# A change to a kernel

A Trainium2 kernel in raw Bass. Each change is traced through the code before it is run; then its result is given, and at the end why.

## The inputs

From the reference program:

~~~python
kernel_name = 'mk_adj_ffn_d2_adj_r2_071bc0'
~~~

The reference program's inputs, by name, type and shape:

~~~text
x: float32 [128, 128, 128]
adj: float32 [128, 128]
L0_gnn_w1_loop: float32 [128, 128]
L0_gnn_w1_neigh: float32 [128, 128]
L0_gnn_b1: float32 [128]
L0_gnn_w2_loop: float32 [128, 128]
L0_gnn_w2_neigh: float32 [128, 128]
L0_gnn_b2: float32 [128]
L0_ffn_U_i: float32 [128, 128]
L0_ffn_V_i: float32 [128, 128]
L0_ffn_b_i: float32 [128]
L0_ffn_U_f: float32 [128, 128]
L0_ffn_V_f: float32 [128, 128]
L0_ffn_b_f: float32 [128]
L0_ffn_U_c: float32 [128, 128]
L0_ffn_V_c: float32 [128, 128]
L0_ffn_b_c: float32 [128]
L0_ffn_U_o: float32 [128, 128]
L0_ffn_V_o: float32 [128, 128]
L0_ffn_b_o: float32 [128]
L1_gnn_Wc: float32 [128, 128]
L1_gnn_bc: float32 [128]
L1_gnn_g1: float32 [128]
L1_gnn_be1: float32 [128]
L1_gnn_Wq: float32 [128, 128]
L1_gnn_Wk: float32 [128, 128]
L1_gnn_Wv: float32 [128, 128]
L1_gnn_Wo: float32 [128, 128]
L1_gnn_bo: float32 [128]
L1_gnn_g2: float32 [128]
L1_gnn_be2: float32 [128]
L1_gnn_W1: float32 [128, 256]
L1_gnn_b1: float32 [256]
L1_gnn_W2: float32 [256, 128]
L1_gnn_b2: float32 [128]
L1_gnn_g3: float32 [128]
L1_gnn_be3: float32 [128]
L1_ffn_Wr: float32 [128, 8]
L1_ffn_W1s: float32 [128, 512]
L1_ffn_b1s: float32 [512]
L1_ffn_W2s: float32 [512, 128]
L1_ffn_b2s: float32 [128]
L1_ffn_W1p: float32 [8, 128, 512]
L1_ffn_b1p: float32 [8, 512]
L1_ffn_W2p: float32 [8, 512, 128]
L1_ffn_b2p: float32 [8, 128]
~~~

## The kernel

This version passes the check below. Parts that the changes do not touch are left out, as marked.

~~~python
from contextlib import ExitStack
import concourse.bass as bass
from concourse import mybir
P = 128
G = 4
BANK = G * P
SLOTS = 2
HEADS = 4
HD = P // HEADS
# ... lines 10 to 21 stand in the diff
def build(nc, t):
    B, N, D = t["x"].shape
    assert B == N == D == P
    J = B // (G * SLOTS)
    ctx = ExitStack()
    with ctx:
        def sb(name, shape, dt=F32):
            return ctx.enter_context(nc.sbuf_tensor(name, shape, dt))
        sems = {}
        def sem(name, *which):
            key = "_".join([name, *map(str, which)])
            if key not in sems:
                sems[key] = ctx.enter_context(nc.semaphore(key))
            return sems[key]
        psum = ctx.enter_context(nc.psum_tensor("psum", [P, 8, BANK], F32))
# ... lines 37 to 40 left out
        def nth(n, per_pass, k):
            return n * per_pass + (k + 1 - per_pass)
# ... lines 43 to 49 stand in the diff
            "a_cols_psum": ("a_xt_psum", "a_h1t_psum", "a_z2_psum", "a_h2t_psum", "a_x1t_psum"),
            "a_cols": ("a_xt", "a_h1t", "a_z2", "a_h2t", "a_x1t"),
            "c_cols_psum": ("c_xp_psum", "c_x1t_psum", "c_ot_psum", "c_x2t_psum", "c_x4t_psum"),
# ... lines 53 to 62 stand in the diff
        def at(step, s, n):
            name, per_pass, k = PLACE[step]
            return sem(name, s), nth(n, per_pass, k) + AHEAD.get(name, 0)
# ... lines 66 to 68 left out
        def bank(s, k):
            return psum[:, 4 * s + k, :]
        def squares(ap):
            return ap.rearrange("p (b f) -> p b f", b=G)
# ... lines 73 to 79 stand in the diff
        W = {}
# ... lines 81 to 88 left out
        up_w = sb("up_w", [P, 1 + EXPERTS, FF])
        down_w = sb("down_w", [P, 1 + EXPERTS, FC, P])
        up_b = sb("up_b", [P, 1 + EXPERTS, FC])
        down_b = sb("down_b", [EXPERTS + 1, P])
        col_b = sb("col_b", [P, 8])
        gate_b = sb("gate_b", [P, 3])
# ... lines 95 to 97 left out
        def row(name):
            return row_b[:, ROWS.index("L1_gnn_" + name), :].unsqueeze(1).to_broadcast([P, G, P])
# ... lines 100 to 136 stand in the diff
            sp.dma_start(adj[:], t["adj"]).then_inc(sem("adj_loaded"), 16)
            for name in ("L0_gnn_w1_loop", "L0_gnn_w1_neigh", "L0_gnn_w2_loop", "L0_gnn_w2_neigh"):
                sp.dma_start(W[name][:], t[name]).then_inc(sem("l0_loaded"), 16)
            for k, name in enumerate(("L0_gnn_b1", "L0_gnn_b2")):
                sp.dma_start(col_b[:, k:k + 1], t[name].unsqueeze(1)).then_inc(sem("l0_loaded"), 16)
            with sp.Fori(0, J) as j:
                batch = early(sp, *((j * SLOTS + s) * G for s in range(SLOTS)))
                stored, normed = early(sp, 16 * j + 1, norm("a2", "normed", 0, j + 1)[1])
                for s in range(SLOTS):
                    sp.wait_ge(sem("x1_stored", s), stored)
# ... lines 147 to 149 left out
                    sp.dma_start(x1_dram[:, bass.ds(batch[s], G), :], squares(tile(s, 0))).then_inc(sem("x1_stored", s), 16)
            for s in range(SLOTS):
                sp.wait_ge(sem("x1_stored", s), 16 * J + 1)
            with sp.Fori(0, J) as j:
                batch = early(sp, *((j * SLOTS + s) * G for s in range(SLOTS)))
                added, done = early(sp, at("c_x3", 0, j)[1], j + 2)
                for s in range(SLOTS):
                    sp.wait_ge(rises("c_x3", s), added)
# ... lines 158 to 166 stand in the diff
            nc.gpsimd.memset(ones[:], 1.0)
# ... lines 168 to 173 left out
            nc.gpsimd.iota(expert_no[:], pattern=[[0, G], [1, EXPERTS]], base=0, channel_multiplier=0,
                           allow_small_or_imprecise_dtypes=True)
# ... lines 176 to 182 stand in the diff
            nc.gpsimd.tensor_copy(ident_h[:], ident[:]).then_inc(sem("consts"), 1)
            def inverse_deviation(tag, s, n):
                pool.wait_ge(*norm(tag, "moments", s, n))
                nc.gpsimd.tensor_tensor(rstd[:, s, :], moments[:, s, :, 1], eps_tile[:], ALU.add).then_inc(norm(tag, "var", s, n)[0], 1)
                pool.wait_ge(*norm(tag, "var", s, n))
                nc.gpsimd.tensor_tensor(rstd[:, s, :], rstd[:, s, :], half_neg[:], ALU.pow).then_inc(norm(tag, "rstd", s, n)[0], 1)
# ... lines 189 to 194 stand in the diff
                        inverse_deviation(tag, s, j + 1)
# ... lines 196 to 214 left out
            with pool.Fori(0, J) as j:
                n = j + 1
# ... lines 217 to 223 stand in the diff
                        inverse_deviation(tag, s, n)
# ... lines 225 to 229 left out
                    vector_sum("c_x2_b2", s, n, at("c_x2n", s, n), tile(s, 3), tile(s, 5), row("b2"))
# ... lines 231 to 236 stand in the diff
            def carry_wait():
                V.tensor_copy(waiting[:], ones[:, 0:1])
            def layer_norm(tag, s, n, src, dst):
                for b in range(G):
                    last = V.bn_stats(stats[:, s, b, :], squares(src)[:, b, :])
                last.then_inc(norm(tag, "stats", s, n)[0], 1)
                dve.wait_ge(*norm(tag, "stats", s, n))
                carry_wait()
                for b in range(G):
                    last = V.bn_aggr(moments[:, s, b, :], stats[:, s, b, :])
                last.then_inc(norm(tag, "moments", s, n)[0], 1)
# ... lines 248 to 254 stand in the diff
                dve.wait_ge(*norm(tag, "normed", s, n))
                V.tensor_tensor(squares(ap), squares(ap), row(gain), ALU.mult).then_inc(rises(tag + "_gained", s), 1)
# ... lines 257 to 347 left out
            V.tensor_scalar(row_any[:], bank(0, 0)[:, 0:P], HD ** -0.5, None, ALU.mult).then_inc(sem("row_any"), 1)
            dve.wait_ge(sem("row_any"), 1)
# ... lines 350 to 368 stand in the diff
                return psum[:, 4 * s:4 * s + HEADS, :].rearrange("p h (b m) -> p (h b) m", b=G)
            with dve.Fori(0, J) as j:
# ... lines 371 to 426 left out
                for s in range(SLOTS):
# ... lines 428 to 431 left out
                    layer_norm("c4", s, n, tile(s, 1), None)
                for s in range(SLOTS):
# ... lines 434 to 454 stand in the diff
                    last.then_inc(rises("d_top", s), 1)
                    dve.wait_ge(*at("d_top", s, n))
                    carry_wait()
                    for b in range(G):
                        last = V.max_index(best_idx[:, s, b, :], R[3][:, b, :], R[2][:, b, :])
                    last.then_inc(rises("d_idx", s), 1)
                    V.tensor_tensor(R[0][:, :, 0], R[3][:, :, 0], R[3][:, :, 1], ALU.add).then_inc(rises("d_den", s), 1)
# ... lines 462 to 492 stand in the diff
# ... lines 493 to 498 left out
            with act.Fori(0, J) as j:
# ... lines 500 to 512 left out
                for s in range(SLOTS):
                    act.wait_ge(*at("a_x1t_psum", s, n))
                    b0 = (j * SLOTS + s) * G
                    A.copy(states[:, 1:, bass.ds(b0, G)].rearrange("p n b -> p b n"), squares(bank(s, 3))).then_inc(rises("a_x1t", s), 1)
            act.wait_ge(sem("gates_scaled"), 1)
# ... lines 518 to 530 stand in the diff
                for s in range(SLOTS):
                    act.wait_ge(*at("c_xp_psum", s, n))
                    A.copy(tile(s, 2), bank(s, 1)).then_inc(rises("c_xp", s), 1)
# ... lines 534 to 539 left out
                for s in range(SLOTS):
                    act.wait_ge(sem("c_sub", s), n)
                    A.activation(tile(s, 7, HEADS), tile(s, 7, HEADS), ACT.Exp).then_inc(sem("c_exp", s), 1)
# ... lines 543 to 549 stand in the diff
                for s in range(SLOTS):
                    act.wait_ge(*at("c_x2t_psum", s, n))
                    A.copy(tile(s, 2), bank(s, 0)).then_inc(rises("c_x2t", s), 1)
# ... lines 553 to 556 left out
                for s in range(SLOTS):
                    act.wait_ge(*at("c_x4t_psum", s, n))
# ... lines 559 to 573 stand in the diff
            def transposes(s, src, k, done, rows=P):
                for b in range(G):
                    last = T.transpose(squares(bank(s, k))[:rows, b, :], src[:, b, :], ident[:])
                last.then_inc(done, 1)
            def by_square(s, k, left, right, done, start=True, stop=True):
                for b in range(G):
                    last = T.matmul(squares(bank(s, k))[:, b, :], left[:, b, :], right, start=start and b == 0,
# ... lines 581 to 636 left out
            def input_part(now, k):
                for g in range(3):
                    T.matmul(gate_bank(k, g), gate_u[:, g, :], states[:, now, :], start=(g != 1), stop=False, skip_group_check=True)
            def state_part(now, k):
# ... lines 641 to 659 stand in the diff
            pe.wait_ge(sem("mask"), 1)
            pe.wait_ge(sem("recurrence_done"), 1)
            def scores(s):
# ... lines 663 to 665 left out
                for b in range(G):
                    for h in range(HEADS):
                        rows = slice(h * HD, (h + 1) * HD)
                        last = T.matmul(squares(bank(s, h))[:, b, :], tile(s, 4)[rows, b * P:(b + 1) * P],
                                        tile(s, 5)[rows, b * P:(b + 1) * P], start=False, stop=True, skip_group_check=True)
                last.then_inc(sem("c_s_psum", s), 1)
# ... lines 672 to 678 stand in the diff
            with pe.Fori(0, J) as j:
# ... lines 680 to 686 stand in the diff
# ... lines 687 to 707 left out
                            pe.wait_ge(sem("c_pt", s), nth(n, HEADS, h - 2))
# ... lines 709 to 727 left out
                for s in range(SLOTS):
                    for b in range(G):
                        for k in range(2):
                            if b == 0:
                                pe.wait_ge(sem("c_up", s), nth(n, 2, k))
                            last = T.matmul(squares(bank(s, 0))[:, b, :], squares(tile(s, 7 + k))[:, b, :], w2_gnn[:, k, :],
                                            start=(b == 0 and k == 0), stop=(k == 1), skip_group_check=True)
# ... lines 735 to 774 stand in the diff
# ... lines 775 to 778 left out
def kernel(**inputs):
# ... lines 780 to 784 left out
    arrays, tensors = {}, {}
    for name in _IN:
# ... lines 787 to 793 stand in the diff
~~~

## The check

Each version is built for the chip and then run in the instruction-level simulator with its race detector on. The run must end, and the outputs must be finite and agree with the reference within bounds. A version can fail by a data race, a semaphore race, a deadlock, NaN or inf, wrong values, a read of memory that it has not written, or a refusal by the build. The simulator fills memory that was never written with NaN and refuses most reads of bytes that still belong to an earlier tile. The race detector takes semaphore waits and drains, with what follows from them, as order. Queue order serves between TensorE's matmuls and transposes, except in the row-tile case below; on another engine it does not order a compute instruction's write after an earlier compute instruction's read, whatever the distance. It also counts as data races, when nothing orders them, two engines on one PSUM bank and 32-partition quadrant, reads included; two matmuls from different row tiles of one tiling mode into one bank and quadrant; and two Pool instructions in which different Q7 cores both read or both write the same 16 partitions, the cores being counted from each operand's start partition. A wait on an engine's compute instruction covers its earlier compute instructions. Most reads of SBUF or PSUM bytes last written under another tensor's name are refused, padding included.

## Change 1, to the kernel above

~~~diff
--- before.py
+++ after.py
@@ -10,12 +10,21 @@
 EXPERTS = 8
 FF = 512
 FC = FF // P
+TOP = 2
+ROW = P + 4
+TILE = 512
+SUB = TILE // P
+TOKENS = P * P
+REGION = TOKENS + TILE
+TILES = (TOP * TOKENS + EXPERTS * (TILE - 1)) // TILE
+TILES += TILES % 2
 SQUARINGS = 28
 EPS = 1e-5
 L1_LOADS = 16 * (7 + 1 + 1 + 1 + 1 + EXPERTS + 2 + 2 + 2 + 9)
 F32 = mybir.dt.float32
 BF16 = mybir.dt.bfloat16
 U32 = mybir.dt.uint32
+I32 = mybir.dt.int32
 ALU = mybir.AluOpType
 ACT = mybir.ActivationFunctionType
 AX = mybir.AxisListType
@@ -43,7 +52,9 @@
         SHARED = {
             "a_rows_psum": ("a_z1_psum", "a_h1_psum", "a_h2_psum"),
             "a_rows": ("a_z1", "a_h1", "a_x_half"),
-            "r_parts": ("r_hc", "r_ic"),
+            "r_cells": ("r_hc", "r_ic", "r_cell", "r_state"),
+            "r_z_psum": ("r_zic_psum", "r_zo_psum"),
+            "r_tanhs": ("r_gates", "r_out_gate", "r_tanh"),
             "c_rows_psum": ("c_hs_psum", "c_h_psum", "c_wo_psum", "c_ff_psum"),
             "c_qkv_psum": ("c_q_psum", "c_k_psum", "c_v_psum"),
             "c_sums": ("c_x1_bo", "c_x2_b2"),
@@ -53,10 +64,17 @@
             "c_cols": ("c_xp", "c_x1t", "c_ot", "c_x2t", "c_x4t"),
             "c_rows": ("c_x2", "c_h", "c_res2", "c_res3", "c_x3"),
             "c_gains": ("c2_gained", "c2_shifted", "c3_gained", "c_x2n", "c4_gained", "c4_shifted"),
-            "d_route": ("d_max", "d_sub", "d_top", "d_idx", "d_den", "d_inv", "d_w", "d_idxf", "d_eq0", "d_part0",
-                        "d_eq1", "d_part1"),
+            "d_psum": ("d_logits_psum", "d_places_psum", "d_maskt_psum", "d_down_psum"),
+            "d_act": ("d_exp", "d_maskt"),
+            "d_route": ("d_max", "d_sub", "d_top", "d_idx", "d_den", "d_inv", "d_w", "d_idxf", "d_eq0", "d_eq1",
+                        "d_chosen", "d_part0", "d_part1", "d_mask", "d_place", "d_prod0", "d_prod1",
+                        "d_slot0", "d_slot1", "d_slots"),
+            "m_psum": ("m_xt_psum", "m_up0_psum", "m_up1_psum", "m_up2_psum", "m_up3_psum", "m_down_psum"),
+            "m_act": ("m_xt", "m_h0", "m_h1", "m_h2", "m_h3"),
+            "m_weights": ("m_is_first", "m_diff", "m_part", "m_weight"),
         }
-        AHEAD = {"a_cols": 1, "c_rows": 1, "y_done": 1, "x1_stored": 1, "out_stored": 1}
+        AHEAD = {"a_cols": 1, "c_rows": 1, "y_done": 1, "x1_stored": 1, "out_stored": 1, "rows_free": 1,
+                 "m_psum": 1, "m_y": 1, "m_free": 1}
         PLACE = {step: (name, len(steps), k) for name, steps in SHARED.items() for k, step in enumerate(steps)}
         def rises(step, s):
             return sem(PLACE[step][0], s)
@@ -73,7 +91,7 @@
         def attended(s, half):
             return bank(s, 2 + half)[:, 0:2 * HEADS * (HD + 1)].rearrange("p (b h d) -> p b h d", b=2, h=HEADS)
         states = sb("states", [P, N + 1, B])
-        room = sb("room", [P, SLOTS, 17, BANK])
+        room = sb("room", [P, SLOTS, 16, BANK])
         v_ones = sb("v_ones", [P, SLOTS, G, HEADS, HD + 1])
         def tile(s, k, n=1):
             return room[:, s, k:k + n, :].rearrange("p a f -> p (a f)")
@@ -100,37 +118,43 @@
         adj = sb("adj", [P, P])
         adj_t = sb("adj_t", [P, P])
         lap_t = sb("lap_t", [P, P])
-        sym = sb("sym", [P, P])
-        power = sb("power", [P, P])
         ident = sb("ident", [P, P])
         ident_h = sb("ident_h", [P, P], BF16)
         ones = sb("ones", [P, P])
         mask_add = sb("mask_add", [P, HEADS, P], BF16)
         row_any = sb("row_any", [P, P])
-        tmp = sb("tmp", [P, P])
-        tmp2 = sb("tmp2", [P, P])
         sc = sb("sc", [P, 16])
         expert_no = sb("expert_no", [P, G, EXPERTS])
         half_neg = sb("half_neg", [P, G])
         eps_tile = sb("eps_tile", [P, G])
-        starts = sb("starts", [P, 16])
+        starts = sb("starts", [P, 32])
         waiting = sb("waiting", [P, 1])
-        cell = sb("cell", [P, B])
-        state_cell = sb("state_cell", [P, B])
-        in_cand = sb("in_cand", [P, B])
-        gates = sb("gates", [P, 2, 3, B])
-        cell_tanh = sb("cell_tanh", [P, B])
+        sym, power, tmp, tmp2 = (tile(1, 12)[:, k * P:(k + 1) * P] for k in range(4))
+        cell, state_cell, in_cand, cell_tanh = (tile(0, 12)[:, k * B:(k + 1) * B] for k in range(4))
+        gates = tile(0, 13, 2)[:, 0:6 * B].rearrange("p (k g b) -> p k g b", k=2, g=3)
         stats = sb("stats", [P, SLOTS, G, 6])
         moments = sb("moments", [P, SLOTS, G, 2])
         rstd = sb("rstd", [P, SLOTS, G])
         top = sb("top", [P, SLOTS, HEADS * G])
         inv_sum = sb("inv_sum", [P, SLOTS, 2, 2, HEADS])
-        router = sb("router", [P, SLOTS, 8, G, EXPERTS])
+        router = sb("router", [P, SLOTS, 12, G, EXPERTS])
         best_idx = sb("best_idx", [P, SLOTS, G, 8], U32)
+        routed = sb("routed", [P, SLOTS, G, ROW])
+        padding = sb("padding", [P, ROW])
+        token_no = sb("token_no", [P, B], I32)
+        before = sb("before", [P, P])
+        region_at = sb("region_at", [P, EXPERTS])
+        next_row = sb("next_row", [P, EXPERTS])
+        row_idx = sb("row_idx", [P, SLOTS, G, TOP], U32)
+        row_weight = sb("row_weight", [P, SLOTS, 4, SUB])
+        tile_at = sb("tile_at", [P, TILES], I32)
+        tile_expert = sb("tile_expert", [P, TILES], I32)
+        next_row_i = sb("next_row_i", [P, EXPERTS], I32)
         mask_t = sb("mask_t", [EXPERTS + 1, SLOTS, BANK])
         x1_dram = nc.dram_tensor("x1_scratch", [N, B, D], F32, kind="Internal").ap()
         x_rows = t["x"].rearrange("b n d -> n b d")
-        out_rows = t["out"].rearrange("b n d -> n b d")
+        out_rows = t["out"][0:TOKENS, :].rearrange("(b n) d -> n b d", n=N)
+        routed_dram = nc.dram_tensor("routed_rows", [EXPERTS * REGION + TILE, ROW], F32, kind="Internal").ap()
         block = ctx.enter_context(nc.Block())
         @block.sync
         def _(sp):
@@ -158,9 +182,26 @@
                     sp.dma_start(squares(tile(s, 0)), x1_dram[:, bass.ds(batch[s], G), :]).then_inc(sem("c_x1_in", s), 16)
                 for s in range(SLOTS):
                     sp.wait_ge(sem("y_done", s), done)
-                    sp.dma_start(out_rows[:, bass.ds(batch[s], G), :], squares(tile(s, 12))).then_inc(sem("out_stored", s), 16)
+                    sp.dma_start(out_rows[:, bass.ds(batch[s], G), :], squares(tile(s, 11))).then_inc(sem("out_stored", s), 16)
+            sp.dma_start(t["out"][TOKENS:, :], padding[:, 0:P]).then_inc(sem("padded"), 16)
+            for s in range(SLOTS):
+                sp.wait_ge(sem("scattered", s), 16 * G * TOP * J)
+            sp.wait_ge(sem("tables"), 1)
+            padding_tile = padding[:].unsqueeze(1).to_broadcast([P, SUB, ROW])
+            for e in range(EXPERTS + 1):
+                at_row = EXPERTS * REGION if e == EXPERTS else sp.value_load(
+                    next_row_i[0:1, e:e + 1], min_val=e * REGION, max_val=e * REGION + TOKENS)
+                sp.dma_start(routed_dram[bass.ds(at_row, TILE), :].rearrange("(a p) d -> p a d", p=P),
+                             padding_tile).then_inc(sem("padded"), 16)
+            sp.wait_ge(sem("padded"), 16 * (EXPERTS + 2))
             for s in range(SLOTS):
                 sp.wait_ge(sem("out_stored", s), 16 * J + 1)
+            with sp.Fori(0, TILES // SLOTS) as j:
+                for s in range(SLOTS):
+                    at_row = sp.value_load(tile_at[0:1, bass.ds(j * SLOTS + s, 1)], min_val=0, max_val=EXPERTS * REGION)
+                    sp.wait_ge(sem("m_free", s), j + 1)
+                    sp.dma_start(routed[:, s, :, :], routed_dram[bass.ds(at_row, TILE), :].rearrange(
+                        "(a p) d -> p a d", p=P)).then_inc(sem("m_rows_in", s), 16)
         @block.gpsimd
         def _(pool):
             nc.gpsimd.memset(ident[:], 0.0).then_inc(sem("p_zero"), 1)
@@ -176,7 +217,16 @@
             for k, name in enumerate(AHEAD):
                 for s in range(SLOTS):
                     nc.gpsimd.memset(starts[:, SLOTS * k + s:SLOTS * k + s + 1], 0.0).then_inc(sem(name, s), 1)
-            pool.wait_ge(sem("p_zero"), 1)
+            nc.gpsimd.memset(padding[:], 0.0).then_inc(sem("p_zero"), 1)
+            nc.gpsimd.iota(token_no[:], pattern=[[P, B]], base=0, channel_multiplier=1)
+            nc.gpsimd.iota(region_at[:], pattern=[[REGION, EXPERTS]], base=0, channel_multiplier=0,
+                           allow_small_or_imprecise_dtypes=True)
+            nc.gpsimd.iota(next_row[:], pattern=[[REGION, EXPERTS]], base=0, channel_multiplier=0,
+                           allow_small_or_imprecise_dtypes=True).then_inc(sem("d_counted"), 1)
+            pool.wait_ge(sem("p_zero"), 2)
+            nc.gpsimd.iota(padding[:, ROW - 1:ROW].bitcast(I32), pattern=[[0, 1]], base=TOKENS, channel_multiplier=1)
+            nc.gpsimd.affine_select(out=before[:], in_=ones[:], compare_op=ALU.is_gt, fill=0.0, base=0,
+                                    pattern=[[1, P]], channel_multiplier=-1)
             nc.gpsimd.affine_select(out=ident[:], in_=ident[:], compare_op=ALU.not_equal, fill=1.0, base=0,
                                     pattern=[[-1, P]], channel_multiplier=1).then_inc(sem("ident"), 1)
             pool.wait_ge(sem("ident"), 1)
@@ -189,6 +239,8 @@
             def vector_sum(tag, s, n, ready, out, a, b):
                 pool.wait_ge(*ready)
                 nc.gpsimd.tensor_tensor(squares(out), squares(a), b, ALU.add).then_inc(rises(tag, s), 1)
+            def carry_wait_pool(k):
+                return nc.gpsimd.tensor_tensor(starts[:, k:k + 1], ones[:, 0:1], ones[:, 0:1], ALU.mult)
             with pool.Fori(0, J) as j:
                 for tag in ("a1", "a2"):
                     for s in range(SLOTS):
@@ -217,7 +269,7 @@
                 for s in range(SLOTS):
                     pool.wait_ge(sem("y_done", s), n)
                     b0 = (j * SLOTS + s) * G
-                    nc.gpsimd.tensor_copy(squares(tile(s, 11)),
+                    nc.gpsimd.tensor_copy(squares(tile(s, 6)),
                                           states[:, 1:, bass.ds(b0, G)].rearrange("p n b -> p b n")).then_inc(sem("c_hs", s), 1)
                 for tag in ("c1", "c2"):
                     for s in range(SLOTS):
@@ -231,6 +283,36 @@
                 for tag in ("c4", "c5"):
                     for s in range(SLOTS):
                         inverse_deviation(tag, s, n)
+                for s in range(SLOTS):
+                    pool.wait_ge(*at("d_slots", s, n))
+                    carry_wait_pool(24 + s)
+                    for b in range(G):
+                        for k in range(TOP):
+                            pool.indirect_dma_start(
+                                routed_dram, bass.IndirectOffsetOnAxis(ap=row_idx[:, s, b, k:k + 1], axis=0),
+                                routed[:, s, b, :], None).then_inc(sem("scattered", s), 16)
+                for s in range(SLOTS):
+                    pool.wait_ge(sem("scattered", s), 16 * G * TOP * n)
+                    carry_wait_pool(26 + s).then_inc(sem("rows_free", s), 1)
+            for s in range(SLOTS):
+                pool.wait_ge(sem("y_done", s), J + 1)
+            nc.gpsimd.iota(tile(0, 3)[:, 0:EXPERTS * (TOKENS // TILE)], pattern=[[0, EXPERTS], [TILE, TOKENS // TILE]],
+                           base=0, channel_multiplier=0, allow_small_or_imprecise_dtypes=True)
+            nc.gpsimd.iota(tile(0, 9)[:, 0:TILES], pattern=[[1, TILES]], base=0, channel_multiplier=0,
+                           allow_small_or_imprecise_dtypes=True).then_inc(sem("table_consts"), 1)
+            pool.wait_ge(sem("padded"), 16 * (EXPERTS + 2))
+            for s in range(SLOTS):
+                pool.wait_ge(sem("out_stored", s), 16 * J + 1)
+            with pool.Fori(0, TILES // SLOTS) as j:
+                for s in range(SLOTS):
+                    pool.wait_ge(sem("m_y", s), j + 2)
+                    carry_wait_pool(28 + s)
+                    for a in range(SUB):
+                        pool.indirect_dma_start(
+                            t["out"], bass.IndirectOffsetOnAxis(ap=routed[:, s, a, ROW - 1:ROW].bitcast(U32), axis=0),
+                            squares(tile(s, 11))[:, a, :], None, compute_op=ALU.add).then_inc(sem("m_added", s), 16)
+                    pool.wait_ge(sem("m_added", s), 16 * SUB * (j + 1))
+                    carry_wait_pool(30 + s).then_inc(sem("m_free", s), 1)
         @block.vector
         def _(dve):
             V = nc.vector
@@ -248,7 +330,7 @@
             def normalize(tag, s, n, src, dst):
                 dve.wait_ge(*norm(tag, "rstd", s, n))
                 for b in range(G):
-                    last = V.tensor_scalar(squares(dst)[:, b, :], squares(src)[:, b, :], moments[:, s, b, 0:1],
+                    last = V.tensor_scalar((dst if len(dst.shape) == 3 else squares(dst))[:, b, :], squares(src)[:, b, :], moments[:, s, b, 0:1],
                                            rstd[:, s, b:b + 1], ALU.subtract, ALU.mult)
                 last.then_inc(norm(tag, "normed", s, n)[0], 1)
             def gain_and_shift(tag, s, n, ap, gain, shift):
@@ -350,19 +432,19 @@
             def recur(pair, n, k):
                 now = pair * 2 + k
                 V.scalar_tensor_tensor(state_cell[:], states[:, now, :], 0.5, cell[:], ALU.mult, ALU.mult).then_inc(rises("r_hc", k), 1)
-                dve.wait_ge(sem("r_gates", k), n)
+                dve.wait_ge(*at("r_gates", k, n))
                 V.scalar_tensor_tensor(in_cand[:], gates[:, k, 0, :], 1.0, gates[:, k, 1, :], ALU.add, ALU.mult).then_inc(rises("r_ic", k), 1)
                 dve.wait_ge(*at("r_ic", k, n))
                 dve.wait_ge(*at("r_hc", k, n))
-                V.tensor_tensor(cell[:], state_cell[:], in_cand[:], ALU.add).then_inc(sem("r_cell", k), 1)
-                dve.wait_ge(sem("r_cell", k), n)
-                dve.wait_ge(sem("r_tanh", k), n)
-                V.scalar_tensor_tensor(states[:, now + 1, :], gates[:, k, 2, :], 1.0, cell_tanh[:], ALU.add, ALU.mult).then_inc(sem("r_state", k), 1)
-                dve.wait_ge(sem("r_state", k), n)
+                V.tensor_tensor(cell[:], state_cell[:], in_cand[:], ALU.add).then_inc(rises("r_cell", k), 1)
+                dve.wait_ge(*at("r_cell", k, n))
+                dve.wait_ge(*at("r_tanh", k, n))
+                V.scalar_tensor_tensor(states[:, now + 1, :], gates[:, k, 2, :], 1.0, cell_tanh[:], ALU.add, ALU.mult).then_inc(rises("r_state", k), 1)
+                dve.wait_ge(*at("r_state", k, n))
             with dve.Fori(0, N // 2) as pair:
                 for k in range(2):
                     recur(pair, pair + 1, k)
-            dve.wait_ge(sem("r_state", 1), N // 2)
+            dve.wait_ge(*at("r_state", 1, N // 2))
             V.tensor_copy(sc[:, 12:13], ones[:, 0:1]).then_inc(sem("recurrence_done"), 1)
             dve.wait_ge(sem("l1_loaded"), L1_LOADS)
             def scores_of(s):
@@ -434,21 +516,22 @@
                     normalize("c4", s, n, tile(s, 1), tile(s, 1))
                     gain_and_shift("c4", s, n, tile(s, 1), "g3", "be3")
                     dve.wait_ge(sem("out_stored", s), 16 * j + 1)
-                    V.tensor_tensor(tile(s, 12), tile(s, 0), tile(s, 1), ALU.add).then_inc(rises("c_x3", s), 1)
+                    V.tensor_tensor(tile(s, 11), tile(s, 0), tile(s, 1), ALU.add).then_inc(rises("c_x3", s), 1)
                     dve.wait_ge(*at("c_x3", s, n))
-                    layer_norm("c5", s, n, tile(s, 12), None)
-                for s in range(SLOTS):
-                    normalize("c5", s, n, tile(s, 12), tile(s, 1))
+                    layer_norm("c5", s, n, tile(s, 11), None)
+                for s in range(SLOTS):
+                    dve.wait_ge(sem("rows_free", s), n)
+                    normalize("c5", s, n, tile(s, 11), routed[:, s, :, 0:P])
                 for s in range(SLOTS):
                     logits = bank(s, 0)[:, 0:G * EXPERTS].rearrange("p (b e) -> p b e", b=G)
-                    R = [router[:, s, k] for k in range(7)]
-                    dve.wait_ge(sem("d_logits_psum", s), n)
+                    R = [router[:, s, k] for k in range(12)]
+                    dve.wait_ge(*at("d_logits_psum", s, n))
                     V.tensor_reduce(R[0][:, :, 0], logits, AX.X, ALU.max).then_inc(rises("d_max", s), 1)
                     dve.wait_ge(*at("d_max", s, n))
                     V.tensor_tensor(R[1], logits, R[0][:, :, 0:1].to_broadcast([P, G, EXPERTS]), ALU.subtract).then_inc(rises("d_sub", s), 1)
                 for s in range(SLOTS):
-                    R = [router[:, s, k] for k in range(7)]
-                    dve.wait_ge(sem("d_exp", s), n)
+                    R = [router[:, s, k] for k in range(12)]
+                    dve.wait_ge(*at("d_exp", s, n))
                     carry_wait()
                     for b in range(G):
                         last = V.max(R[3][:, b, :], R[2][:, b, :])
@@ -462,31 +545,98 @@
                     dve.wait_ge(*at("d_den", s, n))
                     V.reciprocal(R[0][:, :, 1], R[0][:, :, 0]).then_inc(rises("d_inv", s), 1)
                     dve.wait_ge(*at("d_inv", s, n))
-                    V.tensor_tensor(R[0][:, :, 2:4], R[3][:, :, 0:2], R[0][:, :, 1:2].to_broadcast([P, G, 2]), ALU.mult).then_inc(rises("d_w", s), 1)
+                    V.tensor_tensor(routed[:, s, :, P:P + TOP], R[3][:, :, 0:2], R[0][:, :, 1:2].to_broadcast([P, G, 2]), ALU.mult).then_inc(rises("d_w", s), 1)
                     dve.wait_ge(*at("d_idx", s, n))
                     V.tensor_copy(R[0][:, :, 4:6], best_idx[:, s, :, 0:2]).then_inc(rises("d_idxf", s), 1)
                     dve.wait_ge(*at("d_w", s, n))
                     dve.wait_ge(*at("d_idxf", s, n))
-                    for k in range(2):
-                        V.tensor_tensor(R[4 + k], expert_no[:], R[0][:, :, 4 + k:5 + k].to_broadcast([P, G, EXPERTS]), ALU.is_equal).then_inc(rises(f"d_eq{k}", s), 1)
-                        dve.wait_ge(*at(f"d_eq{k}", s, n))
-                        V.tensor_tensor(R[4 + k], R[4 + k], R[0][:, :, 2 + k:3 + k].to_broadcast([P, G, EXPERTS]), ALU.mult).then_inc(rises(f"d_part{k}", s), 1)
-                        dve.wait_ge(*at(f"d_part{k}", s, n))
-                    V.tensor_tensor(R[6], R[4], R[5], ALU.add).then_inc(sem("d_mask", s), 1)
-                    dve.wait_ge(sem("d_mask", s), n)
-                for e in range(1 + EXPERTS):
-                    for s in range(SLOTS):
-                        y = tile(s, 12)
-                        dve.wait_ge(sem("d_down_psum", s), nth(n, 1 + EXPERTS, e))
-                        if e == 0:
-                            V.tensor_tensor(y, y, bank(s, 2), ALU.add).then_inc(sem("d_y", s), 1)
-                            dve.wait_ge(sem("d_y", s), nth(n, EXPERTS, e))
-                            continue
-                        dve.wait_ge(sem("d_y", s), nth(n, EXPERTS, e - 1))
-                        for b in range(G):
-                            last = V.scalar_tensor_tensor(squares(y)[:, b, :], squares(bank(s, 2 + e % 2))[:, b, :],
-                                                          router[:, s, 6, b, e - 1:e], squares(y)[:, b, :], ALU.mult, ALU.add)
-                        last.then_inc(sem("d_y", s) if e < EXPERTS else sem("y_done", s), 1)
+                    for k in range(TOP):
+                        V.tensor_tensor(R[4 + k], expert_no[:], R[0][:, :, 4 + k:5 + k].to_broadcast([P, G, EXPERTS]),
+                                        ALU.is_equal).then_inc(rises(f"d_eq{k}", s), 1)
+                    dve.wait_ge(*at("d_eq1", s, n))
+                    V.tensor_tensor(R[8], R[4], R[5], ALU.add).then_inc(rises("d_chosen", s), 1)
+                    for k in range(TOP):
+                        V.tensor_tensor(R[10 + k], R[4 + k], routed[:, s, :, P + k:P + k + 1].to_broadcast([P, G, EXPERTS]),
+                                        ALU.mult).then_inc(rises(f"d_part{k}", s), 1)
+                    V.tensor_copy(routed[:, s, :, P + 2], best_idx[:, s, :, 0])
+                    V.tensor_copy(routed[:, s, :, P + 3].bitcast(I32), token_no[:, bass.ds((j * SLOTS + s) * G, G)])
+                    dve.wait_ge(*at("d_part1", s, n))
+                    V.tensor_tensor(R[6], R[10], R[11], ALU.add).then_inc(rises("d_mask", s), 1)
+                for s in range(SLOTS):
+                    R = [router[:, s, k] for k in range(12)]
+                    dve.wait_ge(*at("d_places_psum", s, n))
+                    dve.wait_ge(sem("d_counted"), j * SLOTS + s + 1)
+                    V.tensor_tensor(R[9], bank(s, 0)[:, 0:G * EXPERTS].rearrange("p (b e) -> p b e", b=G),
+                                    next_row[:].unsqueeze(1).to_broadcast([P, G, EXPERTS]), ALU.add).then_inc(rises("d_place", s), 1)
+                    dve.wait_ge(*at("d_place", s, n))
+                    V.tensor_tensor(next_row[:], next_row[:], bank(s, 0)[:, G * EXPERTS:(G + 1) * EXPERTS],
+                                    ALU.add).then_inc(sem("d_counted"), 1)
+                    for k in range(TOP):
+                        V.tensor_tensor(R[10 + k], R[4 + k], R[9], ALU.mult).then_inc(rises(f"d_prod{k}", s), 1)
+                    for k in range(TOP):
+                        dve.wait_ge(*at(f"d_prod{k}", s, n))
+                        V.tensor_reduce(R[0][:, :, 6 + k], R[10 + k], AX.X, ALU.add).then_inc(rises(f"d_slot{k}", s), 1)
+                    dve.wait_ge(*at("d_slot1", s, n))
+                    V.tensor_copy(row_idx[:, s, :, :], R[0][:, :, 6:8]).then_inc(rises("d_slots", s), 1)
+                for s in range(SLOTS):
+                    dve.wait_ge(*at("d_down_psum", s, n))
+                    V.tensor_tensor(tile(s, 11), tile(s, 11), bank(s, 2), ALU.add).then_inc(sem("y_done", s), 1)
+            dve.wait_ge(sem("d_counted"), J * SLOTS + 1)
+            wide = lambda s, k: tile(s, k, 2)[:, 0:TILES * EXPERTS].rearrange("p (i e) -> p i e", e=EXPERTS)
+            steps, ge, part = tile(0, 3)[:, 0:EXPERTS * (TOKENS // TILE)], wide(0, 5), wide(0, 7)
+            tile_no, cells = tile(0, 9)[:, 0:TILES], tile(0, 10)
+            count, tiles_of, upto = (cells[:, 8 * k:8 * k + EXPERTS] for k in range(3))
+            expert_f, first_f, within, live, at_f = (cells[:, 32 + TILES * k:32 + TILES * (k + 1)] for k in range(5))
+            made = [0]
+            def then(op):
+                op.then_inc(sem("table_step"), 1)
+                made[0] += 1
+                dve.wait_ge(sem("table_step"), made[0])
+            dve.wait_ge(sem("table_consts"), 1)
+            then(V.tensor_tensor(count, next_row[:], region_at[:], ALU.subtract))
+            then(V.tensor_tensor(steps.rearrange("p (e m) -> p e m", e=EXPERTS), count.unsqueeze(2).to_broadcast(
+                [P, EXPERTS, TOKENS // TILE]), steps.rearrange("p (e m) -> p e m", e=EXPERTS), ALU.is_gt))
+            then(V.tensor_reduce(tiles_of, steps.rearrange("p (e m) -> p e m", e=EXPERTS), AX.X, ALU.add))
+            then(V.tensor_copy(upto, tiles_of))
+            for e in range(1, EXPERTS):
+                then(V.tensor_tensor(upto[:, e:e + 1], upto[:, e - 1:e], tiles_of[:, e:e + 1], ALU.add))
+            then(V.tensor_tensor(ge, tile_no.unsqueeze(2).to_broadcast([P, TILES, EXPERTS]),
+                                 upto.unsqueeze(1).to_broadcast([P, TILES, EXPERTS]), ALU.is_ge))
+            then(V.tensor_reduce(expert_f, ge, AX.X, ALU.add))
+            then(V.tensor_tensor(part, ge, tiles_of.unsqueeze(1).to_broadcast([P, TILES, EXPERTS]), ALU.mult))
+            then(V.tensor_reduce(first_f, part, AX.X, ALU.add))
+            then(V.tensor_tensor(within, tile_no, first_f, ALU.subtract))
+            then(V.tensor_scalar(live, expert_f, EXPERTS - 0.5, float(TILE), ALU.is_lt, ALU.mult))
+            then(V.tensor_tensor(within, within, live, ALU.mult))
+            then(V.tensor_scalar(at_f, expert_f, float(REGION), None, ALU.mult))
+            then(V.tensor_tensor(at_f, at_f, within, ALU.add))
+            then(V.tensor_scalar(expert_f, expert_f, EXPERTS - 1.0, None, ALU.min))
+            then(V.tensor_copy(tile_at[:], at_f))
+            then(V.tensor_copy(tile_expert[:], expert_f))
+            V.tensor_copy(next_row_i[:], next_row[:]).then_inc(sem("tables"), 1)
+            dve.wait_ge(sem("tables"), 1)
+            with dve.Fori(0, TILES // SLOTS) as j:
+                n = j + 1
+                for s in range(SLOTS):
+                    e = dve.value_load(tile_expert[0:1, bass.ds(j * SLOTS + s, 1)], min_val=0, max_val=EXPERTS - 1)
+                    dve.wait_ge(*at("m_down_psum", s, j))
+                    V.tensor_copy(tile(s, 5), up_w[:, bass.ds(e + 1, 1), :].rearrange("p a f -> p (a f)"))
+                    V.tensor_copy(tile(s, 7)[:, 0:FC], up_b[:, bass.ds(e + 1, 1), :].rearrange("p a f -> p (a f)"))
+                    V.tensor_copy(tile(s, 6), down_w[:, bass.ds(e + 1, 1), :, :].rearrange("p a c d -> p (a c d)")).then_inc(sem("m_staged", s), 1)
+                    first, diff, part_w, weight = (row_weight[:, s, k, :] for k in range(4))
+                    dve.wait_ge(sem("m_rows_in", s), 16 * n)
+                    V.tensor_scalar(first, routed[:, s, :, P + 2], expert_no[:, 0, bass.ds(e, 1)], None, ALU.is_equal).then_inc(rises("m_is_first", s), 1)
+                    V.tensor_tensor(diff, routed[:, s, :, P], routed[:, s, :, P + 1], ALU.subtract).then_inc(rises("m_diff", s), 1)
+                    dve.wait_ge(*at("m_diff", s, n))
+                    V.tensor_tensor(part_w, first, diff, ALU.mult).then_inc(rises("m_part", s), 1)
+                    dve.wait_ge(*at("m_part", s, n))
+                    V.tensor_tensor(weight, part_w, routed[:, s, :, P + 1], ALU.add).then_inc(rises("m_weight", s), 1)
+                for s in range(SLOTS):
+                    dve.wait_ge(*at("m_weight", s, n))
+                    dve.wait_ge(sem("m_free", s), n)
+                    dve.wait_ge(*at("m_down_psum", s, n))
+                    V.tensor_tensor(squares(tile(s, 11)), squares(bank(s, 1)),
+                                    row_weight[:, s, 3, :].unsqueeze(2).to_broadcast([P, SUB, P]), ALU.mult).then_inc(sem("m_y", s), 1)
         @block.scalar
         def _(act):
             A = nc.scalar
@@ -518,13 +668,13 @@
             with act.Fori(0, N // 2) as pair:
                 for k in range(2):
                     n = pair + 1
-                    act.wait_ge(sem("r_zic_psum", k), n)
+                    act.wait_ge(*at("r_zic_psum", k, n))
                     A.activation(gates[:, k, 0, :], psum[:, 2 * k, 0:B], ACT.Tanh, bias=gate_b[:, 0:1])
-                    A.activation(gates[:, k, 1, :], psum[:, 2 * k, B:2 * B], ACT.Tanh, bias=gate_b[:, 1:2]).then_inc(sem("r_gates", k), 1)
-                    act.wait_ge(sem("r_zo_psum", k), n)
-                    A.activation(gates[:, k, 2, :], psum[:, 2 * k + 1, 0:B], ACT.Tanh, bias=gate_b[:, 2:3]).then_inc(sem("r_out_gate", k), 1)
-                    act.wait_ge(sem("r_cell", k), n)
-                    A.activation(cell_tanh[:], cell[:], ACT.Tanh, scale=0.5).then_inc(sem("r_tanh", k), 1)
+                    A.activation(gates[:, k, 1, :], psum[:, 2 * k, B:2 * B], ACT.Tanh, bias=gate_b[:, 1:2]).then_inc(rises("r_gates", k), 1)
+                    act.wait_ge(*at("r_zo_psum", k, n))
+                    A.activation(gates[:, k, 2, :], psum[:, 2 * k + 1, 0:B], ACT.Tanh, bias=gate_b[:, 2:3]).then_inc(rises("r_out_gate", k), 1)
+                    act.wait_ge(*at("r_cell", k, n))
+                    A.activation(cell_tanh[:], cell[:], ACT.Tanh, scale=0.5).then_inc(rises("r_tanh", k), 1)
             act.wait_ge(sem("l1_loaded"), L1_LOADS)
             with act.Fori(0, J) as j:
                 n = j + 1
@@ -543,7 +693,7 @@
                 for h in range(HEADS):
                     for s in range(SLOTS):
                         act.wait_ge(sem("c_pt_psum", s), nth(n, HEADS, h))
-                        A.copy(tile(s, 13 + h), bank(s, h % 2)).then_inc(sem("c_pt", s), 1)
+                        A.copy(tile(s, 12 + h), bank(s, h % 2)).then_inc(sem("c_pt", s), 1)
                 for s in range(SLOTS):
                     act.wait_ge(*at("c_ot_psum", s, n))
                     A.copy(tile(s, 2), bank(s, 0)).then_inc(rises("c_ot", s), 1)
@@ -559,15 +709,23 @@
                     A.copy(tile(s, 2), bank(s, 1)).then_inc(rises("c_x4t", s), 1)
                 for s in range(SLOTS):
                     act.wait_ge(*at("d_sub", s, n))
-                    A.activation(router[:, s, 2], router[:, s, 1], ACT.Exp).then_inc(sem("d_exp", s), 1)
-                for s in range(SLOTS):
-                    act.wait_ge(sem("d_maskt_psum", s), n)
-                    A.copy(mask_t[0:EXPERTS, s, :], bank(s, 1)[0:EXPERTS, :]).then_inc(sem("d_maskt", s), 1)
-                for e in range(1 + EXPERTS):
+                    A.activation(router[:, s, 2], router[:, s, 1], ACT.Exp).then_inc(rises("d_exp", s), 1)
+                for s in range(SLOTS):
+                    act.wait_ge(*at("d_maskt_psum", s, n))
+                    A.copy(mask_t[0:EXPERTS, s, :], bank(s, 1)[0:EXPERTS, :]).then_inc(rises("d_maskt", s), 1)
+                for c in range(FC):
+                    for s in range(SLOTS):
+                        act.wait_ge(sem("d_up_psum", s), nth(n, FC, c))
+                        A.activation(tile(s, 12 + c), bank(s, c % 2), ACT.Gelu, bias=up_b[:, 0, c:c + 1]).then_inc(sem("d_up", s), 1)
+            with act.Fori(0, TILES // SLOTS) as j:
+                n = j + 1
+                for s in range(SLOTS):
+                    act.wait_ge(*at("m_xt_psum", s, n))
+                    A.copy(tile(s, 2), bank(s, 0)).then_inc(rises("m_xt", s), 1)
+                for s in range(SLOTS):
                     for c in range(FC):
-                        for s in range(SLOTS):
-                            act.wait_ge(sem("d_up_psum", s), nth(n, FC * (1 + EXPERTS), FC * e + c))
-                            A.activation(tile(s, 13 + c), bank(s, c % 2), ACT.Gelu, bias=up_b[:, e, c:c + 1]).then_inc(sem("d_up", s), 1)
+                        act.wait_ge(*at(f"m_up{c}_psum", s, n))
+                        A.activation(tile(s, 12 + c), bank(s, (1 + c) % 4), ACT.Gelu, bias=tile(s, 7)[:, c:c + 1]).then_inc(rises(f"m_h{c}", s), 1)
         @block.tensor
         def _(pe):
             T = nc.tensor
@@ -641,19 +799,19 @@
                 for g in range(3):
                     last = T.matmul(gate_bank(k, g), gate_v[:, g, :], states[:, now, :], start=False, stop=True, skip_group_check=True)
                     if g == 1:
-                        last.then_inc(sem("r_zic_psum", k), 1)
-                last.then_inc(sem("r_zo_psum", k), 1)
+                        last.then_inc(rises("r_zic_psum", k), 1)
+                last.then_inc(rises("r_zo_psum", k), 1)
             input_part(1, 0)
             state_part(0, 0)
             input_part(2, 1)
             with pe.Fori(0, N // 2 - 1) as pair:
-                pe.wait_ge(sem("r_state", 0), pair + 1)
+                pe.wait_ge(*at("r_state", 0, pair + 1))
                 state_part(pair * 2 + 1, 1)
                 input_part(pair * 2 + 3, 0)
-                pe.wait_ge(sem("r_state", 1), pair + 1)
+                pe.wait_ge(*at("r_state", 1, pair + 1))
                 state_part(pair * 2 + 2, 0)
                 input_part(pair * 2 + 4, 1)
-            pe.wait_ge(sem("r_state", 0), N // 2)
+            pe.wait_ge(*at("r_state", 0, N // 2))
             state_part(N - 1, 1)
             pe.wait_ge(sem("l1_loaded"), L1_LOADS)
             pe.wait_ge(sem("lap_t"), 1)
@@ -672,7 +830,7 @@
             def weighted_values(s, n, h):
                 pe.wait_ge(sem("c_pt", s), nth(n, HEADS, h))
                 for b in range(G):
-                    last = T.matmul(attended(s, b // 2)[:, b % 2, h, :], squares(tile(s, 13 + h))[:, b, :],
+                    last = T.matmul(attended(s, b // 2)[:, b % 2, h, :], squares(tile(s, 12 + h))[:, b, :],
                                     v_ones[:, s, b, h, :], start=(h == 0 and b % 2 == 0), stop=True, skip_group_check=True)
                 if h == HEADS - 1:
                     last.then_inc(sem("c_o_psum", s), 1)
@@ -680,7 +838,7 @@
                 n = j + 1
                 for s in range(SLOTS):
                     pe.wait_ge(sem("c_hs", s), n)
-                    transposes(s, squares(tile(s, 11)), 0, rises("c_hs_psum", s))
+                    transposes(s, squares(tile(s, 6)), 0, rises("c_hs_psum", s))
                 for s in range(SLOTS):
                     pe.wait_ge(*norm("c1", "normed", s, n))
                     by_square(s, 1, squares(tile(s, 1)), lap_t[:], rises("c_xp_psum", s))
@@ -735,40 +893,69 @@
                     last.then_inc(rises("c_ff_psum", s), 1)
                 for s in range(SLOTS):
                     pe.wait_ge(*norm("c5", "normed", s, n))
-                    transposes(s, squares(tile(s, 1)), 1, rises("c_x4t_psum", s))
+                    transposes(s, routed[:, s, :, 0:P], 1, rises("c_x4t_psum", s))
                 for s in range(SLOTS):
                     pe.wait_ge(*at("c_x4t", s, n))
                     for b in range(G):
                         last = T.matmul(bank(s, 0)[:, b * EXPERTS:(b + 1) * EXPERTS], squares(tile(s, 2))[:, b, :],
                                         W["L1_ffn_Wr"][:], start=(b == 0), stop=True, skip_group_check=True)
-                    last.then_inc(sem("d_logits_psum", s), 1)
-                for s in range(SLOTS):
-                    pe.wait_ge(sem("d_mask", s), n)
+                    last.then_inc(rises("d_logits_psum", s), 1)
+                for s in range(SLOTS):
+                    pe.wait_ge(*at("d_chosen", s, n))
+                    chosen = router[:, s, 8]
+                    places = bank(s, 0)[:, 0:(G + 1) * EXPERTS].rearrange("p (b e) -> p b e", b=G + 1)
+                    T.matmul(bank(s, 0)[:, 0:G * EXPERTS], before[:], chosen.rearrange("p b e -> p (b e)"), start=True, stop=False, skip_group_check=True)
+                    for b in range(G):
+                        last = T.matmul(places[:, b + 1:, :], ones[:], chosen[:, b:b + 1, :].to_broadcast([P, G - b, EXPERTS]),
+                                        start=False, stop=(b == G - 1), skip_group_check=True)
+                    last.then_inc(rises("d_places_psum", s), 1)
+                for s in range(SLOTS):
+                    pe.wait_ge(*at("d_mask", s, n))
                     for b in range(G):
                         last = T.transpose(squares(bank(s, 1))[0:EXPERTS, b, :], router[:, s, 6, b, :], ident[:])
-                    last.then_inc(sem("d_maskt_psum", s), 1)
-                for e in range(1 + EXPERTS):
+                    last.then_inc(rises("d_maskt_psum", s), 1)
+                for c in range(FC):
+                    for s in range(SLOTS):
+                        if c == 0:
+                            pe.wait_ge(*at("d_place", s, n))
+                            pe.wait_ge(sem("d_counted"), j * SLOTS + s + 2)
+                        if c == 1:
+                            pe.wait_ge(*at("d_maskt", s, n))
+                        if c >= 2:
+                            pe.wait_ge(sem("d_up", s), nth(n, FC, c - 2))
+                        T.matmul(bank(s, c % 2), up_w[:, 0, c * P:(c + 1) * P], tile(s, 2), start=True, stop=True).then_inc(sem("d_up_psum", s), 1)
+                for s in range(SLOTS):
+                    for b in range(G):
+                        for c in range(FC):
+                            if b == 0:
+                                pe.wait_ge(sem("d_up", s), nth(n, FC, c))
+                            T.matmul(squares(bank(s, 2))[:, b, :], squares(tile(s, 12 + c))[:, b, :], down_w[:, 0, c, :],
+                                     start=(b == 0 and c == 0), stop=False, skip_group_check=True)
+                        last = T.matmul(squares(bank(s, 2))[:, b, :], mask_t[:, s, b * P:(b + 1) * P], down_b[:],
+                                        start=False, stop=True, skip_group_check=True)
+                    last.then_inc(rises("d_down_psum", s), 1)
+            for s in range(SLOTS):
+                pe.wait_ge(sem("y_done", s), J + 1)
+            with pe.Fori(0, TILES // SLOTS) as j:
+                n = j + 1
+                for s in range(SLOTS):
+                    pe.wait_ge(sem("m_rows_in", s), 16 * n)
+                    transposes(s, routed[:, s, :, 0:P], 0, rises("m_xt_psum", s))
+                for s in range(SLOTS):
+                    pe.wait_ge(*at("m_xt", s, n))
+                    pe.wait_ge(sem("m_staged", s), n)
+                    pe.wait_ge(sem("m_y", s), n)
                     for c in range(FC):
-                        for s in range(SLOTS):
-                            if e == 0 and c == 1:
-                                pe.wait_ge(sem("d_maskt", s), n)
-                            if c >= 2:
-                                pe.wait_ge(sem("d_up", s), nth(n, FC * (1 + EXPERTS), FC * e + c - 2))
-                            T.matmul(bank(s, c % 2), up_w[:, e, c * P:(c + 1) * P], tile(s, 2), start=True, stop=True).then_inc(sem("d_up_psum", s), 1)
-                    for s in range(SLOTS):
-                        k = 2 + e % 2
-                        if e >= 2:
-                            pe.wait_ge(sem("d_y", s), nth(n, EXPERTS, e - 2))
-                        for b in range(G):
-                            for c in range(FC):
-                                if b == 0:
-                                    pe.wait_ge(sem("d_up", s), nth(n, FC * (1 + EXPERTS), FC * e + c))
-                                last = T.matmul(squares(bank(s, k))[:, b, :], squares(tile(s, 13 + c))[:, b, :], down_w[:, e, c, :],
-                                                start=(b == 0 and c == 0), stop=(c == FC - 1), skip_group_check=True)
-                            if e == 0:
-                                last = T.matmul(squares(bank(s, k))[:, b, :], mask_t[:, s, b * P:(b + 1) * P], down_b[:],
-                                                start=False, stop=True, skip_group_check=True)
-                        last.then_inc(sem("d_down_psum", s), 1)
+                        T.matmul(bank(s, (1 + c) % 4), tile(s, 5)[:, c * P:(c + 1) * P], tile(s, 2), start=True, stop=True).then_inc(rises(f"m_up{c}_psum", s), 1)
+                for s in range(SLOTS):
+                    for a in range(SUB):
+                        for c in range(FC):
+                            if a == 0:
+                                pe.wait_ge(*at(f"m_h{c}", s, n))
+                            last = T.matmul(squares(bank(s, 1))[:, a, :], squares(tile(s, 12 + c))[:, a, :],
+                                            tile(s, 6)[:, c * P:(c + 1) * P], start=(a == 0 and c == 0), stop=(c == FC - 1),
+                                            skip_group_check=True)
+                    last.then_inc(rises("m_down_psum", s), 1)
     return nc
 _IN = ("x", "adj", "L0_gnn_w1_loop", "L0_gnn_w1_neigh", "L0_gnn_b1", "L0_gnn_w2_loop", "L0_gnn_w2_neigh",
        "L0_gnn_b2", "L0_ffn_U_i", "L0_ffn_V_i", "L0_ffn_b_i", "L0_ffn_U_c", "L0_ffn_V_c", "L0_ffn_b_c",
@@ -787,7 +974,7 @@
         a = _np.ascontiguousarray(inputs[name])
         arrays[f"in_{name}"] = a
         tensors[name] = nc.dram_tensor(f"in_{name}", a.shape, _mybir.dt.from_np(a.dtype), kind="ExternalInput").ap()
-    tensors["out"] = nc.dram_tensor("out_0", (128, 128, 128), _mybir.dt.float32, kind="ExternalOutput").ap()
+    tensors["out"] = nc.dram_tensor("out_0", (128 * 128 + 128, 128), _mybir.dt.float32, kind="ExternalOutput").ap()
     build(nc, tensors)
     r = _run(nc, [arrays], core_ids=[0])
-    return r.results[0]["out_0"]
+    return r.results[0]["out_0"][:128 * 128].reshape(128, 128, 128)
~~~

### Trace

1. Hunks in order.
- Constants: TOP=2, ROW=132, TILE=512, SUB=4, TOKENS=16384, REGION=16896; TILES=(32768+8*511)//512=36856//512=71, made even: 72.
- SHARED: r_cells (4 steps), r_z_psum, r_tanhs, d_psum, d_act, a longer d_route (20), m_psum (6), m_act (5), m_weights (4). AHEAD gains rows_free, m_psum, m_y, m_free.
- room goes from 17 to 16 slots. sym, power, tmp, tmp2 move into tile(1,12). cell, state_cell, in_cand, cell_tanh move into tile(0,12), and gates into tile(0,13..14). New tensors: routed, padding, tables, routed_dram.
- SP: output from tile 11, padding stores, reload of routed rows by value_load.
- Pool: new constants, scatter, table iotas, accumulating scatter into out.
- DVE, ACT, PE: routing, one shared expert in the first loop, a second tile loop.
- Output grows by 128 rows.

2. Start values. AHEAD has nine names, so the memsets use starts columns 0 to 17. starts is 32 wide. carry_wait_pool uses 24 to 31, which are distinct. The name "m_psum" gets +1 from the memset on each s, and at() adds AHEAD. For at("m_down_psum", s, j): per_pass 6, k=5, nth = 6j+(6-6) = 6j, plus 1 = 6j+1. At j=0 this is 1, met by the memset. m_xt_psum at n=1 is 6+(0+1-6)=1, plus 1 = 2. These counts agree.

3. Order of increments in d_route: max, sub, top, idx, den, inv, w, idxf, eq0, eq1, chosen, part0, part1, mask, place, prod0, prod1, slot0, slot1, slots. The code issues exactly that order. m_psum: xt, up0..up3, down, all by PE and matching. m_act: xt, then h0..h3, matching. m_weights: is_first, diff, part, weight, matching. d_psum: logits, places, maskt, down; PE issues places before maskt, matching. d_act: exp, maskt, matching. r_cells: hc, ic, cell, state, all by DVE in that order. r_z_psum: the g==1 increment comes before g==2, so zic then zo. r_tanhs: gates, out_gate, tanh. All agree.

4. Are waits exact enough for a semaphore race? A shared semaphore incremented by one engine's compute instructions completes in order under the check ("A wait on an engine's compute instruction covers its earlier compute instructions"). The DVE wait at j=0, s=0 is for 1. Could DVE's first increment meet it? That increment follows the wait, so no. p_zero: Pool memsets ident (+1) and padding (+1), and the wait is for 2. Nothing else is printed on it. "padded": SP increments it by 16 for 10 DMAs in flight; the wait is for 160 = 16*(8+2), the total of one out-padding store, eight experts and one last. That is a full count. "scattered": each s has 8 DMAs, and Pool waits for 128n before the next round, so full totals hold.

5. SP stores padding into out rows and reads padding[:, 0:P] without a wait on Pool's memset of padding. Does earlier order cover it? SP waited on y_done and on c_x3, which follow DVE work that depends on Pool's c_hs. Pool's c_hs instruction comes after the iota into padding, and a wait on an engine's compute instruction covers its earlier compute instructions. The line `sp.wait_ge(sem("y_done", s), done)` closes this.

6. The padding column 131 is written by iota as int32: TOKENS + p, a row in 16384..16511. It comes after wait p_zero 2. The memset and iota agree in core partitions. Padding rows have x=0 and weights (columns 128, 129) 0, column 130 = 0. The weight is first*(0-0)+0 = 0, so y = 0*finite = 0 is added to out's padding rows, which are zeroed by the SP store. Index uniqueness inside one DMA: a subtile `a` takes rows a*128+p. The padding region is written from next_row with "(a p) d", so row at+a*128+p holds TOKENS+p. A tile starts at region+512*i while padding starts at next_row. A 128-row slice may straddle two padding blocks: rows offset r, r+1,... carry (r mod 128) cyclic, so at most 128 consecutive rows give distinct values. Real tokens are unique inside an expert's region. So each DMA has unique indices.

7. Does the tile read written memory? Expert count c; tiles_of = number of m with 512m < c, m in 0..31, i.e. ceil(c/512). The last tile ends by c+511, inside padding c..c+511. Beyond upto[7], the tile is dead: expert_f = 8, live = 0, within = 0, at_f = 8*REGION = 135168, the last padding block. max_val EXPERTS*REGION allows it, and routed_dram has that +512 rows. Total tiles are at most 71, under 72. For c=16384, region+16384+512 = REGION, which fits.

8. Values in fp32: row numbers reach 135168, exact. The places matmul multiplies 0/1 values, so it is exact. `before[q, p]` = 1 where p - q > 0, and before.T@chosen at p sums chosen[q] for q<p. Then for each b, ones times chosen[b] is added to blocks b+1..G. Block G receives the total. The first matmul has start=True over columns 0..31; the later ones are start=False. Block G (columns 32..39) has its bits cleared by the bank clear, so b=0 overwrites and the rest accumulate. Places of b are the count before plus next_row. The product with eq and the reduction give the slot. For k=0 and 1 the experts differ, given by max_index.

9. The bank (s,0) for places: logits in bank (s,0) are read by DVE up to d_sub; PE waits on d_chosen, later. The up matmul c=0 reuses bank (s,0) after at d_place and d_counted ≥ j*2+s+2. d_counted with j=0, s=0 waits for 2, the DVE's first increment, which read the totals. Good. For c=1, bank (s,1) was read by ACT for d_maskt, and the wait is there. Bank (s,1) for the transposes of the mask: last read by ACT for c_x4t, covered through the x4t wait. Bank (s,2) for down_psum: the earlier reader of bank 2 is in left-out lines; the first version wrote bank 2 at the same place with no added wait.

10. Down bias: mask_t has EXPERTS+1 rows, and the matmul adds mask@down_b, with the shared bias on the ones row. Routed expert down biases are thus in the shared pass, and the m loop has none, which is consistent. mask = sum of parts weighted: R[10]+R[11] reads after part1. R[10] is overwritten later by prod: the earlier reader d_mask is on DVE, and the writer prod0 follows waits on d_place, which covers d_mask. R[9] is written by d_place; its previous readers prod0/1 were waited on in the last pass. R[8] is read by PE; the next pass's write of d_chosen follows d_logits_psum waits of the later pass, covering PE. 

11. routed hazards in the first loop. normalize c5 writes after rows_free ≥ n (1 from the memset; afterwards scatter complete). PE's transposes read columns 0:P, and PE is covered by later waits. d_w writes columns 128,129, also after rows_free. Columns 130 and 131 are written without increment before part1? No: order is part0, part1, then the two copies, then wait part1, then d_mask. d_slots comes later on DVE, so Pool's wait on it covers the copies. best_idx is U32 copied to F32, a conversion; token_no is int32 to int32. row_idx is rewritten next pass after rows_free. best_idx is rewritten in the next pass by max_index: its readers, the idxf copy and the column-130 copy, precede waits on later DVE steps. The column-130 copy has no increment, but is covered by d_mask onward.

12. Scatter DMA versus SP's padding write into routed_dram: SP waits scattered 128*J for both s and J=16. Padding for expert e overruns rows next_row..+511 inside its own region, disjoint from others. Table reading: next_row_i[0:1, e] is written before the `tables` increment. SP then waits 160 before loading rows.

13. Deadlock test in the second loop. DVE at j: waits m_down_psum(s, j) (6j+1), stages, then m_rows_in 16n. SP needs m_free ≥ j+1: 1 from the memset. PE waits m_y ≥ n: 1 at j=0. ACT waits m_up. Bank c=3: (1+3)%4 = 0, and c=0 gives 1. Bank 1 is rewritten for down after h0. Bank 0 for up3 was read by ACT for m_xt, and PE waits m_xt. Next pass bank 0 transposes: h3 was read by ACT, and PE waited on m_h3 before its down matmuls. DVE waits m_free ≥ n before writing tile 11, then m_y. Pool waits m_y ≥ j+2, adds, waits 64(j+1), and raises m_free. SP's reload waits m_free ≥ j+1, but does it cover PE/DVE reads of routed? DVE's m_y follows the weights and PE's down, and Pool waits on m_y. Covered, with row_weight too. No cycle.

14. Tile staging: tile(s,5), (s,6), (s,7) overwritten by DVE at j=0. The tables use wide(0,5) = tiles 5,6, wide(0,7) = tiles 7,8, 576 wide each; all table readers are DVE and waited on. For s=1, old readers are covered by y_done, which DVE itself issued after d_down_psum. Pool's tile(s,5) reads for sums were consumed by DVE. ACT's h reads bias tile(s,7): the m_down_psum wait covers ACT through m_h. Gelu outputs tile(s,12+c) are rewritten only after m_up, after the previous down in PE order.

15. Pool's iotas in tile(0,3) and tile(0,9) occur after y_done ≥ J+1, with different earlier users on DVE, PE and ACT. y_done follows d_down_psum, which covers these. SP's store uses tile 11, and its completion is awaited in out_stored before DVE's first m write? DVE waits m_free ≥ n and m_down_psum. m_free at n=1 is from the memset. m_down_psum needs m_rows_in, which SP issues after `sp.wait_ge(sem("out_stored", s), 16 * J + 1)`, so it is ordered.

16. Out as accumulate target: stores precede through Pool's out_stored wait, and padding rows through padded. The two slots s: DMA adds of s=0 and s=1. Pool waits m_added 64 for s=0 before issuing s=1. But four DMAs of one tile are in flight together, a=0..3. Within an expert real tokens are unique, but padding rows repeat: rows at offset r and r+128 both carry TOKENS+p. So in a partly filled tile with over 128 padding rows, and in a dead tile, a=0 and a=1 both read-modify-write out rows 16384..16511 with no wait between. 17. Does that overlap change a result? Each addend is 0 and the rows are dropped by `[:128 * 128]`, so a lost addition leaves 0. On values it closes. As an access it is a real overlap of unordered read-modify-writes, and the Trainium skill says nothing holds the bytes in between. Whether the detector resolves the data-dependent rows of an indirect destination is not in the printed lines. If it took the whole tensor instead, the eight scatters to routed_dram would conflict as well.

18. Legality. Each VectorE instruction added has at most one PSUM input. Pool touches no PSUM. The accumulating DMAs are on Pool (SWDGE), and plain ones on SP. Space: room loses 4096 bytes, small tensors lose 2048+2048+3072, and additions (routed 4224, router 1024, others about 3 KiB) are smaller. Overlays: cell, gates and sym sit in tiles 12 to 14, whose attention users come after the recurrence; the layer-0 uses of room are left out, as is the clear of cell.

19. Weighing. Counts, banks, tables and the end of the tile list hold on every printed line. The one open fault is the concurrent adds to padding rows (B), possible if the detector follows the row numbers. The riskiest new access otherwise is SP's reload of routed, closed by `sp.wait_ge(sem("m_free", s), j + 1)`. The forecast leans to a pass, with a data race as the alternative.

Verdict before the run: it passes the check (chance of passing: 62 in 100).

### Result

The version failed with a data race.

~~~text
RaceCondition: Single-core race (core 0)
READ(out_0) without proper synchronization with prior op WRITE(out_0) that updates m_added_1 to 432, but this READ only waited on m_added_1 >= 384. Both are SDMA packets (numbered per (queue, engine) ring, over the whole run, in the order their producers registered them): prior is packet #344 on SWDGE queue 0 (qPoolDynamic) engine 0; current is packet #345 on SWDGE queue 0 (qPoolDynamic) engine 0: same ring (engine 0), but no packet from #344 up to (not including) #345 carries DMB, and a bit on the later packet itself orders nothing before it. Remedy: DMB on the earlier packet (or one between  [cut]
Prior Instruction I-629 :  PL DMACopy out=[dt.float32@out_0_set:[[128, 16512], [1, 128]]] in=[dt.float32@room_set+14080:[[16384, 128], [1, 128]], dt.uint32@routed_set+923:[[1056, 128], [1, 1]], R[Pool_last_index_627]] queue=qPoolDynamic mode=Copy oob_is_err=True cce_op=AluOpType.add single_packet=False ant_dge_precooked=False  update:S[m_added_1]+=16
Current Instruction I-632 :  PL DMACopy out=[dt.float32@out_0_set:[[128, 16512], [1, 128]]] in=[dt.float32@room_set+14208:[[16384, 128], [1, 128]], dt.uint32@routed_set+1055:[[1056, 128], [1, 1]], R[Pool_last_index_630]] queue=qPoolDynamic mode=Copy oob_is_err=True cce_op=AluOpType.add single_packet=False ant_dge_precooked=False  update:S[m_added_1]+=16
~~~

## Trying a fix

Steps 16 and 17 found this overlap. For `s=1`, `j=6`, I-629 is `a=2`, raising `m_added_1` to 432; I-632 is `a=3`, ordered only after 384. Both add padding rows. The message is cut within its remedy. Each add needs the preceding add's full count before issue.

~~~diff
--- before.py
+++ after.py
@@ -312,4 +312,7 @@
                             t["out"], bass.IndirectOffsetOnAxis(ap=routed[:, s, a, ROW - 1:ROW].bitcast(U32), axis=0),
                             squares(tile(s, 11))[:, a, :], None, compute_op=ALU.add).then_inc(sem("m_added", s), 16)
+                        if a < SUB - 1:
+                            pool.wait_ge(sem("m_added", s), 16 * (SUB * j + a + 1))
+                            carry_wait_pool(18 + (SUB - 1) * s + a)
                     pool.wait_ge(sem("m_added", s), 16 * SUB * (j + 1))
                     carry_wait_pool(30 + s).then_inc(sem("m_free", s), 1)
~~~

Inside a tile the waits are now for 64j+16, +32 and +48, and the printed wait for 64(j+1) closes the tile, so no two adds are in flight together. The carriers use `starts` columns 18 to 23, which are free, and `m_free` orders their reuse. The scatters into `routed_dram` name distinct rows and need no such wait. The remaining risk is a second fault in later passes or wrong values, since the first run stopped at `j=6`. Chance of passing: 82 in 100.

The patched version passed the check.

The run confirms that waiting for each add's full count cures the overlap (the patched version was not run on a chip). It does not show that every added wait was needed. Adds whose rows are all real tokens of one expert were already disjoint and are now ordered too, so the patch gives up all overlap among a tile's four adds. Numbering padding rows distinctly over `TILE`, with `out` enlarged to match, would keep that overlap.

## Why change 1 failed

Nothing holds a destination's bytes between an accumulate's read and its write, as the Trainium skill's page "DMA: Bandwidth & Descriptors" states. A read after an earlier write is not ordered even within one ring, so being on one ring does not serve here; a wait for the first add's full count does. Before the change no printed DMA accumulated: VectorE summed the experts in SBUF, with a wait on `d_y` between sums.

By the code the padding rows' weights are 0, every addend is 0, and `[:128 * 128]` drops the rows, so the output on a chip would not be harmed (not run).

The trace in hindsight. Step 16 reached the cause, but its pair is loose: in a partly filled tile the padding comes last, so a=2 and a=3 can repeat rows while a=0 and a=1 do not, as in the reported tile. In a dead tile all four repeat. Step 17 is right that the overlap is harmless on values and real as an access, and the check counts unordered accesses whatever they add.

The error is in what step 19 and the verdict made of it. Step 17 left open whether the detector follows the row numbers, and its alternative, a detector that takes the whole tensor, would make the eight scatters to `routed_dram` conflict too. Both readings give a data race, so neither supports 62 for a pass. The only escape was a detector blind to indirect destinations, and nothing printed suggested one.

The runs fit actual rows: earlier groups of four adds without waits between them raised nothing, and the patched version passed with its scatters still unwaited within a group.

Step 9 leaves bank (s, 2) resting on what the first version did, which is no closure. The message does not concern it. Other counts, such as 71 made even to 72 and 6j + 1 for `m_down_psum`, recount correctly.

To carry over. When a change adds several accumulating indirect DMAs before one wait, check that their row numbers are distinct across the whole group, dummy and padding rows included, or wait for one DMA's full count before issuing another that may repeat its rows. A harmless addend does not order the accesses.
